# A change to a kernel

A Trainium2 kernel in raw Bass. Each change is traced through the code before it is run; then its result is given, and at the end why.

## The inputs

From the reference program:

~~~python
kernel_name = 'mk_flamingo_gated_d1_seqx_r8_f01f62'
~~~

The reference program's inputs, by name, type and shape:

~~~text
x: float32 [4, 256, 256]
fside_BxS2xS2_0: float32 [4, 256, 256]
ctx_1024: float32 [4, 256, 128]
g_xattn: float32 [1]
g_ffn: float32 [1]
L0_ffn_expert_wealth: float32 [8]
L0_ffn_conf_W: float32 [8, 256]
L0_ffn_conf_b: float32 [8]
L0_ffn_base_gate: float32 [256, 896]
L0_ffn_base_up: float32 [256, 896]
L0_ffn_base_down: float32 [896, 256]
L0_ffn_gate_A: float32 [8, 256, 64]
L0_ffn_gate_B: float32 [8, 64, 896]
L0_ffn_up_A: float32 [8, 256, 64]
L0_ffn_up_B: float32 [8, 64, 896]
L0_ffn_down_A: float32 [8, 896, 64]
L0_ffn_down_B: float32 [8, 64, 256]
~~~

## The kernel

This version passes the check below. Parts that the changes do not touch are left out, as marked.

~~~python
from contextlib import ExitStack
import concourse.bass as bass
from concourse import mybir
ALU = mybir.AluOpType
ACT = mybir.ActivationFunctionType
F32 = mybir.dt.float32
F32R = mybir.dt.float32r
I32 = mybir.dt.int32
U32 = mybir.dt.uint32
BF16 = mybir.dt.bfloat16
AX_X = mybir.AxisListType.X
P = 128
# ... lines 13 to 32 left out
def build(nc, x, fside, ctxw, g_xattn, g_ffn, wealth, conf_W, conf_b,
          base_gate, base_up, base_down, gate_A, gate_B, up_A, up_B, down_A, down_B, xn, gun, yg, out):
    NB, S, H = x.shape
    I2 = ctxw.shape[2]
    E, _, R = gate_A.shape
    I = base_gate.shape[1]
    ER = E * R
    SCALING = 16.0 / 64.0
    TB = S // P
    NT = NB * TB
# ... lines 43 to 45 left out
    NG = K * NT
# ... lines 47 to 49 left out
    PT = pair_tiles(PAIRS, G)
    assert yg.shape[0] == PAIRS + PT * P and GR == P and NG * P == 2 * NB * S
    assert PT % 2 == 1
    LATE = 2
    assert TB == 2 and HC == 2 and I2 == P and ER == 512 and IH <= 512 and fside.shape[1] == S
    stack = ExitStack()
    with stack:
# ... lines 57 to 62 left out
        xs_all = sb("x_resid", [P, NT, H])
# ... lines 64 to 73 left out
        dest = sb("dest", [P, PT], I32)
        tok = sb("tok", [P, PT], I32)
        mask = sb("mask", [P, G, GE])
        share = sb("share", [P, K, NT])
        warm = sb("warm", [P, 1])
        gates = sb("gates", [P, 2])
        latew = sb("latew", [P, LATE])
# ... lines 81 to 86 left out
        with part1:
            def s1(name, shape, dt=F32):
                return sb(name, shape, dt, part1)
            bst = s1("bst", [P, NT, 6])
            mv = s1("mv", [P, NT, 2])
            rstd = s1("rstd", [P, NT])
# ... lines 93 to 108 left out
            bst2 = s1("bst2", [P, NT, 6])
            mv2 = s1("mv2", [P, NT, 2])
            rstd2 = s1("rstd2", [P, NT])
# ... lines 112 to 117 left out
            bids = s1("bids", [P, NT, E])
            eq = s1("eq", [P, NT, E])
            pick = s1("pick", [P, K, NT, E])
# ... lines 121 to 149 left out
            best = s1("best", [P, 2, NT])
            key = s1("key", [P, NT])
            tiebreak = s1("tiebreak", [P, E])
            dif = s1("dif", [P, NT])
# ... lines 154 to 166 left out
                brow = sb("brow", [P, 3, I], F32, quant)
            quant = ExitStack()
            with quant:
# ... lines 170 to 173 left out
                lates = sb("lates", [P, NG, LATE], F32, quant)
                lateb = sb("lateb", [P, NG, 3, LATE], BF16, quant)
        part2 = ExitStack()
        with part2:
# ... lines 178 to 195 left out
            nil = raw[:, 0, 0:H]
            icount = raw[:, 2:4, :].rearrange("p a w -> p (a w)")[:, 0:NT * P].bitcast(I32)
            latet = s2("latet", [P, LATE])
            onehot = s2("onehot", [P, LATE, NT * P], F32R)
# ... lines 200 to 206 left out
        with part3:
            yr = sb("yr", [P, K, NT, H], F32, part3)
            y_hi = sb("y_hi", [P, LATE, H], F32R, part3)
            y_lo = sb("y_lo", [P, LATE, H], F32R, part3)
# ... lines 211 to 237 left out
        s_made, s_copied = sem("s_made"), sem("s_copied")
# ... lines 239 to 241 left out
        s_conf, s_resid, s_wlo2 = sem("s_conf"), sem("s_resid"), sem("s_wlo2")
# ... lines 243 to 263 left out
        s_prep, d_nil, s_onehot = sem("s_prep"), sem("d_nil"), sem("s_onehot")
# ... lines 265 to 294 left out
        CH_1 = len(chunks)
# ... lines 296 to 301 left out
        NCH = len(chunks)
        landed = []
        for n in range(NCH):
            landed.append((landed[n - RING] if n >= RING else 0) + 16 * len(chunks[n][0]))
        PRE = NT - 2
        def results(b, k):
            g0 = (k * NT + TB * b) * P
            return yg[g0:g0 + TB * P, :].rearrange("(t p) h -> p t h", p=P)
# ... lines 310 to 317 left out
        def at(i, n=1):
            return slice(i, i + n) if isinstance(i, int) else bass.ds(i, n)
# ... lines 320 to 336 left out
        def _(sp):
# ... lines 338 to 342 left out
            for n, (moves, _, _, _) in enumerate(chunks):
                if n >= RING:
                    sp.wait_ge(s_wlo, min(n - RING + 1, CH_1))
# ... lines 346 to 349 left out
            sp.wait_ge(d_nil, 16 * LATE)
            sp.wait_ge(d_y, 16 * (PT - LATE))
# ... lines 352 to 360 left out
        def _(pool):
# ... lines 362 to 368 left out
            g.affine_select(out=ident[:, :], in_=ident[:, :], compare_op=ALU.not_equal, fill=1.0, base=0,
                            pattern=[[-1, P]], channel_multiplier=1).then_inc(s_ident, 1)
# ... lines 371 to 374 left out
            g.affine_select(out=before[:, :], in_=before[:, :], compare_op=ALU.is_ge, fill=0.0, base=-1,
                            pattern=[[1, P]], channel_multiplier=-1).then_inc(s_before, 1)
# ... lines 377 to 381 left out
            g.iota(icol[:, :], pattern=[[1, P]], base=0, channel_multiplier=0).then_inc(s_iota, 1)
            g.iota(irow[:, :], pattern=[[1, 1]], base=0, channel_multiplier=1).then_inc(s_iota, 1)
            g.iota(ipad[:, :], pattern=[[P, PT]], base=PAIRS, channel_multiplier=1).then_inc(s_iota, 1)
            def split_lo(n):
                _, hi, lo, width = chunks[n]
                src = raw[:, n % RING, 0:width]
                if n >= CH_DA:
                    src = src.rearrange("p (c h) -> p c h", h=H)
                pool.wait_ge(s_whi, n + 1)
                g.tensor_tensor(lo, src, hi, ALU.subtract).then_inc(s_wlo, 1)
            lo_done = [0]
            def lo(count):
                for _ in range(count):
                    split_lo(lo_done[0])
                    lo_done[0] += 1
            pool.wait_ge(s_expo, 2)
            exponents = expo[:, :].unsqueeze(1).to_broadcast([P, HC, 2])
            def rstd_of(b):
                pool.wait_ge(s_var, b + 1)
                vs = mv[:, TB * b:TB * (b + 1), 1]
                g.tensor_scalar(vs, vs, LN_EPS, None, ALU.add).then_inc(s_eps, 1)
                pool.wait_ge(s_eps, b + 1)
                g.tensor_tensor(rstd[:, TB * b:TB * (b + 1)], vs, expo[:, 0:1].to_broadcast([P, TB]), ALU.pow).then_inc(s_rstd, 1)
            def roots(b):
                pool.wait_ge(s_ratio, b + 1)
                g.tensor_tensor(s_rs[:, b], ratio1[:, b, :].unsqueeze(2).to_broadcast([P, HC, 2]), exponents, ALU.pow).then_inc(s_srs, 1)
            def roots2(b):
                pool.wait_ge(s_ratio2, b + 1)
                g.tensor_tensor(s_rs2[:, b, :], ratio2[:, b:b + 1].to_broadcast([P, 2]), expo[:, :], ALU.pow).then_inc(s_srs2, 1)
            def rstd2_of(b):
                pool.wait_ge(s_var2, b + 1)
                vs = mv2[:, TB * b:TB * (b + 1), 1]
                g.tensor_scalar(vs, vs, LN_EPS, None, ALU.add).then_inc(s_eps2, 1)
                pool.wait_ge(s_eps2, b + 1)
                g.tensor_tensor(rstd2[:, TB * b:TB * (b + 1)], vs, expo[:, 0:1].to_broadcast([P, TB]), ALU.pow).then_inc(s_rstd2, 1)
            rstd_of(0)
            rstd_of(1)
            rstd_of(2)
            lo(1)
            roots(0)
            lo(4)
            roots(1)
            lo(1)
            roots(2)
            rstd_of(3)
            lo(5)
            roots2(0)
            roots(3)
            lo(3)
            roots2(1)
            lo(2)
            rstd2_of(0)
            lo(2)
            roots2(2)
            lo(1)
            roots2(3)
            lo(3)
            rstd2_of(1)
            lo(1)
            rstd2_of(2)
            lo(3)
            rstd2_of(3)
            lo(CH_P - lo_done[0])
            def gather(j):
                if j:
                    pool.wait_ge(s_xT, j)
                g.indirect_dma_start(out=xin[:, :], out_offset=None, in_=xn,
                                     in_offset=bass.IndirectOffsetOnAxis(ap=tok[:, j:j + 1], axis=0)).then_inc(d_xin, 16)
            def gather_base(j):
                if j >= 3:
                    pool.wait_ge(s_gadd, j - 2)
                    pool.wait_ge(s_uadd, j - 2)
                g.indirect_dma_start(out=bin_[:, (j + 1) % 2].rearrange("p a i -> p (a i)"), out_offset=None, in_=gun,
                                     in_offset=bass.IndirectOffsetOnAxis(ap=tok[:, j:j + 1], axis=0)).then_inc(d_bin[j % 2], 16)
            def scatter(j):
                pool.wait_ge(s_yc, j + 1)
                g.indirect_dma_start(out=yg, out_offset=bass.IndirectOffsetOnAxis(ap=dest[:, j:j + 1], axis=0),
                                     in_=yb[:, :], in_offset=None).then_inc(d_y, 16)
            pool.wait_ge(s_plan, 1)
            pool.wait_ge(d_xn, 16 * NB)
            pool.wait_ge(s_share, 3)
# ... lines 463 to 468 stand in the diff
                if g >= 2:
                    pool.wait_ge(s_turned, 2 * (g - 1))
                nc.gpsimd.tensor_copy(held_B[:, g % 2], pair_B(g, 0)).then_inc(s_held, 1)
            pool.wait_ge(s_direct, 1)
            gather_base(1)
            pool.wait_ge(s_direct, 2)
# ... lines 475 to 504 stand in the diff
                    late_onehot(j - 8)
            for b in range(NB):
                pool.wait_ge(s_out1, TB * (b + 1))
                pool.wait_ge(s_second, b + 1)
                bt = slice(TB * b, TB * (b + 1))
                g.tensor_tensor(xs_all[:, bt, :], xs_all[:, bt, :], yr[:, 1, bt, :], ALU.add).then_inc(s_both, 1)
        @block.scalar
        def _(act):
            a = nc.scalar
            wv = fside.rearrange("b (j p) h -> p b j h", p=P)
            cv = ctxw.rearrange("b (j p) h -> p b j h", p=P)
            a.dma_start(gin[:, 0:1], g_xattn.rearrange("(a e) -> a e", a=1).to_broadcast([P, 1])).then_inc(d_gates, 16)
            a.dma_start(gin[:, 1:2], g_ffn.rearrange("(a e) -> a e", a=1).to_broadcast([P, 1])).then_inc(d_gates, 16)
            for b in range(NB):
                a.dma_start(q1[:, b, 2:4, :], wv[:, b]).then_inc(d_w[b], 16)
            def split(count, end=CH_1):
                for _ in range(count):
                    if done[0] >= end:
                        break
                    n = done[0]
                    _, hi, _, width = chunks[n]
                    src = raw[:, n % RING, 0:width]
                    if n >= CH_DA:
                        src = src.rearrange("p (c h) -> p c h", h=H)
                    act.wait_ge(d_raw[n % RING], landed[n])
                    a.copy(hi, src).then_inc(s_whi, 1)
                    done[0] += 1
            done = [0]
            act.wait_ge(d_gates, 32)
            a.activation(gates[:, :], gin[:, :], ACT.Tanh).then_inc(s_gate, 1)
            act.wait_ge(s_ident, 1)
            act.wait_ge(s_gate, 1)
            a.activation(identg[:, :], ident[:, :], ACT.Copy, scale=gates[:, 0:1]).then_inc(s_identg, 1)
            act.wait_ge(s_expo, 2)
            a.activation(warm[:, :], expo[:, 1:2], ACT.Silu).then_inc(s_warm, 1)
            a.dma_start(cW[:, :], conf_W).then_inc(d_cW, 16)
            for b in range(NB):
                a.dma_start(q2[:, b, 2:4, :], cv[:, b]).then_inc(d_c[b], 16)
            a.dma_start(rows[:, 0, :], conf_b.rearrange("(a e) -> a e", a=1).to_broadcast([P, E])).then_inc(d_small, 16)
            a.dma_start(rows[:, 1, :], wealth.rearrange("(a e) -> a e", a=1).to_broadcast([P, E])).then_inc(d_small, 16)
            act.wait_ge(s_rounder, 2)
            def scale(b):
                act.wait_ge(s_inv1, b + 1)
                for i in range(4):
                    a.activation(q1[:, b, i, :], q1[:, b, i, :], ACT.Identity, scale=inv1[:, b, i:i + 1],
                                 bias=rounder[:, 0:1]).then_inc(s_scaled, 1)
            def q1T_out(b):
                if b >= 2:
                    act.wait_ge(s_mm1, b - 1)
                for w in range(2):
                    act.wait_ge(s_q1Tp, 2 * b + w + 1)
                    a.activation(q1T[:, b % 2, w].rearrange("p c s -> p (c s)"), A[b + 4 * w][:, :], ACT.Identity,
                                 bias=rounder[:, 1:2]).then_inc(s_q1T, 1)
            def w_row(b):
                act.wait_ge(s_wbc, b + 1)
                if b:
                    act.wait_ge(s_deq1, b)
                a.copy(rowb[:, 0, :], A[4 + b][:, 0:S]).then_inc(s_wrow, 1)
            def c_row(b):
                act.wait_ge(s_cbc, b + 1)
                if b:
                    act.wait_ge(s_deq2, b)
                a.copy(rowb[:, 1, :], A[4 + b][:, 0:S]).then_inc(s_crow, 1)
            def silu1(b):
                act.wait_ge(s_deq1, b + 1)
                a.activation(A[4 + b][:, 0:2 * I2].rearrange("p (j q) -> p j q", j=TB), hq[:, b % 2, :, 0:I2], ACT.Silu).then_inc(s_sg, 1)
            def scale2(b):
                act.wait_ge(s_inv2, b + 1)
                for i in range(4):
                    a.activation(q2[:, b, i, :], q2[:, b, i, :], ACT.Identity, scale=inv2[:, b, i:i + 1],
                                 bias=rounder[:, 0:1]).then_inc(s_scaled2, 1)
            def q2T_out(b):
                act.wait_ge(s_q2Tp, b + 1)
                if b >= 2:
                    act.wait_ge(s_mm2, b - 1)
                a.activation(q2T[:, b % 2].rearrange("p w s -> p (w s)"), A[4 + b][:, :], ACT.Identity,
                             bias=rounder[:, 1:2]).then_inc(s_q2T, 1)
            def resid(b):
                act.wait_ge(s_x2, TB * (b + 1))
                a.copy(xs_all[:, TB * b:TB * (b + 1), :].rearrange("p t h -> p (t h)"), A[b][:, :]).then_inc(s_resid, 1)
# ... lines 585 to 798 left out
            unit_out(4 * NT - 1)
            xa_out(1)
            split(NCH - CH_1, NCH)
            xa_hi(1)
            a.activation(warm[:, :], gates[:, 0:1], ACT.Silu).then_inc(s_warm, 1)
            for i in range(3):
                act.wait_ge(d_bn[i], 16 * len(range(i, 2 * NT, 3)))
# ... lines 806 to 813 left out
            def late_hi(j, source):
                i = j - (PT - LATE)
# ... lines 816 to 835 left out
        def _(dve):
# ... lines 837 to 1014 left out
            def row(r):
                return rows[:, r, :].unsqueeze(1).to_broadcast([P, NT, E])
            def per_tile(ap):
                return ap.unsqueeze(2).to_broadcast([P, NT, E])
            dve.wait_ge(s_conf, 1)
            dve.wait_ge(d_small, 32)
            v.tensor_tensor(bids[:, :, :], A[1][:, 0:NT * E].rearrange("p (t e) -> p t e", t=NT), row(0), ALU.add).then_inc(s_logit, 1)
            dve.wait_ge(s_sig, 1)
            dve.wait_ge(s_tiebreak, E)
            tiebreak_b = tiebreak[:, :].unsqueeze(1).to_broadcast([P, NT, E])
# ... lines 1025 to 1100 left out
            link(v.tensor_copy(dest[:, :], destf[:, :]))
            v.tensor_scalar(tok[:, :], dest[:, :], NT * P - 1, None, ALU.bitwise_and).then_inc(s_plan, 1)
# ... lines 1103 to 1105 left out
            link(v.tensor_tensor(lates[:, :, :], attile[:, :, PT - LATE:PT],
                                 share[:, :, :].rearrange("p k t -> p (k t)").unsqueeze(2).to_broadcast([P, NG, LATE]), ALU.mult))
# ... lines 1108 to 1122 left out
            for n in range(CH_P, CH_1 - 1):
                split_lo(n)
            dve.wait_ge(s_latep, 1)
            v.tensor_reduce(latew[:, :], A[6][:, 256:256 + 3 * LATE].rearrange("p (a i) -> p i a", a=3), AX_X, ALU.add).then_inc(s_latew, 1)
# ... lines 1127 to 1188 left out
            def late_lo(n):
                _, hi, lo, width = chunks[n]
                dve.wait_ge(s_whi, n + 1)
                v.tensor_tensor(lo, raw[:, n % RING, 0:width].rearrange("p (c h) -> p c h", h=H), hi, ALU.subtract).then_inc(s_wlo2, 1)
# ... lines 1193 to 1201 left out
            split_lo(CH_1 - 1)
            x_lo(1)
            for n in range(CH_1, NCH):
                late_lo(n)
            xa_lo(1)
            for i in range(3):
                dve.wait_ge(d_bn[i], 16 * len(range(i, 2 * NT, 3)))
# ... lines 1209 to 1217 left out
            def late_lo_rows(j, source):
                i = j - (PT - LATE)
# ... lines 1220 to 1244 left out
        def _(pe):
# ... lines 1246 to 1370 left out
            def base(t):
# ... lines 1372 to 1465 left out
            for g in range(NG):
                ins = m.matmul(A[6][:, 256:256 + 3 * LATE], atrow[:, g, :], lateb[:, g].rearrange("p a i -> p (a i)"),
# ... lines 1468 to 1496 left out
            def expand_B(j, gu, i, e, first=False):
                if i == 0:
                    pe.wait_ge(s_xalo, j + 1)
                    if first:
                        pe.wait_ge(s_wlo, CH_B)
                        pe.wait_ge(s_copied, 4 * NT - 1)
# ... lines 1503 to 1526 left out
            def down_products(j, chunks_, first=False):
                if chunks_[0] == 0:
                    pe.wait_ge(s_Wd, 2 * (j + 1))
                    if first:
                        pe.wait_ge(s_wlo2, NCH - CH_1)
# ... lines 1532 to 1612 left out
            unit(4 * NT - 1)
# ... lines 1614 to 1618 left out
            pe.wait_ge(s_copied, 4 * NT)
# ... lines 1620 to 1634 left out
            pe.wait_ge(s_onehot, LATE)
            for i in range(LATE):
                pe.wait_ge(s_ylo, i + 1)
                for b in range(NB):
                    for y in (y_hi, y_lo):
                        for t in range(TB):
                            q = (TB * b + t) * P
                            ins = m.matmul(late_bank(b)[:, t * H:(t + 1) * H], onehot[:, i, q:q + P], y[:, i, :],
                                           start=(i == 0 and t == 0 and y is y_hi), stop=(i == LATE - 1), skip_group_check=True)
                    if i == LATE - 1:
# ... lines 1645 to 1669 left out
~~~

## The check

Each version is built for the chip and then run in the instruction-level simulator with its race detector on. The run must end, and the outputs must be finite and agree with the reference within bounds. A version can fail by a data race, a semaphore race, a deadlock, NaN or inf, wrong values, a read of memory that it has not written, or a refusal by the build. The simulator fills memory that was never written with NaN and refuses most reads of bytes that still belong to an earlier tile.

## Change 1, to the kernel above

~~~diff
--- before.py
+++ after.py
@@ -463,6 +463,17 @@
             gather(0)
             gather(1)
             gather(2)
+            def late_prep():
+                pool.wait_ge(s_wlo2, NCH - CH_1)
+                g.memset(nil[:, :], 0.0).then_inc(s_prep, 1)
+                g.iota(icount[:, :], pattern=[[1, NT * P]], base=0, channel_multiplier=0).then_inc(s_prep, 1)
+                g.tensor_copy(latet[:, :], tok[:, PT - LATE:PT]).then_inc(s_prep, 1)
+            def late_rows():
+                pool.wait_ge(s_prep, 1)
+                for i in range(LATE):
+                    g.indirect_dma_start(out=yg, out_offset=bass.IndirectOffsetOnAxis(ap=dest[:, PT - LATE + i:PT - LATE + i + 1], axis=0),
+                                         in_=nil[:, :], in_offset=None).then_inc(d_nil, 16)
+            late_prep()
             for i in range(3):
                 pool.wait_ge(d_bn[i], 16 * len(range(i, 2 * NT, 3)))
             def hold_B(g):
@@ -475,30 +486,22 @@
             hold_B(0)
             gather_base(2)
             hold_B(1)
-            def late_rows():
-                pool.wait_ge(s_wlo2, NCH - CH_1)
-                g.memset(nil[:, :], 0.0).then_inc(s_prep, 1)
-                g.iota(icount[:, :], pattern=[[1, NT * P]], base=0, channel_multiplier=0).then_inc(s_prep, 1)
-                g.tensor_copy(latet[:, :], tok[:, PT - LATE:PT]).then_inc(s_prep, 1)
-                pool.wait_ge(s_prep, 1)
-                for i in range(LATE):
-                    g.indirect_dma_start(out=yg, out_offset=bass.IndirectOffsetOnAxis(ap=dest[:, PT - LATE + i:PT - LATE + i + 1], axis=0),
-                                         in_=nil[:, :], in_offset=None).then_inc(d_nil, 16)
             def late_onehot(i):
                 pool.wait_ge(s_prep, 3)
                 g.tensor_scalar(onehot[:, i, :], icount[:, :], latet[:, i:i + 1], None, ALU.is_equal).then_inc(s_onehot, 1)
             for j in range(3, PT + 4 - LATE):
                 if j < PT:
                     gather(j)
+                if j == 3:
+                    late_rows()
+                if j >= 4:
+                    scatter(j - 4)
                 if j - 1 < G:
                     hold_B(j - 1)
-                if j >= 4:
-                    scatter(j - 4)
                 if j < PT:
                     gather_base(j)
                 if j == G + 2:
                     g.tensor_copy(held_dB, pair_dB(0)).then_inc(s_held, 1)
-                    late_rows()
                 if j == 8:
                     pool.wait_ge(s_turned, 2 * G + 1)
                 if 8 <= j < 8 + LATE:
~~~

### Trace

1. The hunks in order.
   - Hunk 1 defines `late_prep()`: wait `s_wlo2`, memset `nil`, iota `icount`, copy `tok[:, PT-LATE:PT]` to `latet`, three `s_prep` increments. It defines `late_rows()` as two scatters of `nil` into `yg` on `d_nil`. `late_prep()` is called after `gather(2)` and before the `d_bn` waits.
   - Hunk 2 drops the old combined definition, calls `late_rows()` at `j == 3` instead of `j == G + 2`, and puts `scatter(j - 4)` ahead of `hold_B(j - 1)`. Buffers: `raw`, `latet`, `dest`, `tok`, `yg`, `yb`, `held_B`.

2. Constants. `rstd_of(0..3)` gives NB = 4; TB = 2, so NT = 8 and S = 256. NG*P = 2*NB*S gives NG = 16 and K = 2. `GR == P` with R = 64 (the last dimension of `L0_ffn_gate_A`) and ER = 512 gives GE = 2, E = 8, G = 4. Thus `hold_B(2)` is at j = 3, `hold_B(3)` at j = 4, `held_dB` at j = 6.

3. Can `pool.wait_ge(s_wlo2, NCH - CH_1)` block Pool for ever, now that `hold_B` and `gather_base` sit behind it? The increments come from `late_lo(n)` on DVE, which follows `split_lo(CH_1 - 1)` and `x_lo(1)` and precedes DVE's own `d_bn` wait. They need ACT's `split(NCH - CH_1, NCH)`, which follows `unit_out(4 * NT - 1)` and `xa_out(1)`, and also precedes ACT's `d_bn` wait. `gather(0)` to `gather(2)` are issued already, so tile 1's input is available. SP's late loads wait at most `s_wlo >= CH_1`, supplied before `late_lo`. No printed link on this chain uses `s_held` or `d_bin`. PE's order around `xa(1)` is left out; the printed chain closes.

4. Does `nil` or `icount` overwrite a `raw` slot still being read? `late_lo(n)` reads `raw[:, n % RING]` after `s_whi >= n + 1`, so ACT's read of that chunk is over too. The last `s_wlo2` increment stands behind every late reader, and the earlier ones are behind the refills through `s_wlo`. The wait moved along with the memset. `icount` is NT*P = 1024 int32 over two slots; `nil` is in slot 0, so they are disjoint. The memset and iota write SBUF, legal for GpSimd.

5. `latet` is a part2 tile and can lie on bytes of part1 or its `quant` stack. Is an old reader still live? `lateb` is read by the PE matmuls that lead to `s_latep`, and DVE waits `s_latep` before `late_lo`; `lates` is earlier. `tok` is complete by `s_plan`. A remaining possibility is a buffer feeding the DMAs counted by `d_bn`, since `late_prep` now runs before that wait. Its placement is in omitted lines, so no overlap can be shown. This remains a residual risk.

6. `s_prep`: memset gives 1, iota 2, copy 3, all from Pool in this order. `late_rows` waits 1 before reading `nil`; `late_onehot` waits 3 before reading `icount` and `latet`. The split leaves the writer of each name ahead of its first reader, with its wait. The Trainium skill's GPSIMD page warns that consecutive Pool instructions are no barrier between cores; the semaphore waits cover these reads.

7. The `nil` scatters at j = 3 write rows `dest[:, PT-LATE+i]`, while normal scatters use columns 0 to PT-LATE-1. The loop ends at j = PT+3-LATE, whose `scatter` index is PT-1-LATE. No column is shared. SP waits `d_nil` 16*LATE and `d_y` 16*(PT-LATE), so both totals still match: 2 and PT-2 DMAs.

8. Swap at j = 4: does `scatter(0)`, waiting `s_yc >= 1`, need `hold_B(3)`? Before it, groups 0 to 2 are held, and `gather_base(3)` at j = 3 has already required `s_gadd` and `s_uadd` of 1. So tile 0's gate and up results exist without group 3. Only tile 0's down product remains; whether PE waits for group 3 before it is left out. `hold_B(3)` needs only `s_turned >= 4`, groups 0 and 1. At j = 5 `hold_B` no longer occurs, so later trips are unaffected by the swap. At j = 6 `held_dB` already followed `scatter(2)`.

9. Does earlier issue disturb `xin` or `yb`? `gather(j)` keeps its `s_xT` wait and `scatter` its `s_yc` wait; `gather_base` keeps its adds. Nothing is lost there.

10. No printed line yields a fault. The riskiest new access is the early write of `nil` and `icount` in `raw`, closed by `pool.wait_ge(s_wlo2, NCH - CH_1)`. The residual risks are PE's hidden order at j = 4 (a hang) and the overlay under `latet` (a race). The forecast is a pass.

Verdict before the run: it passes the check (chance of passing: 66 in 100).

### Result

The version failed with a data race.

~~~text
RaceCondition: Single-core race (core 0)
WRITE(latet) without proper synchronization with prior op READ(brow) that updates d_bn0 to 96, but this WRITE only waited on d_bn0 >= 80. The prior op is SDMA packets on HWDGE queue of Activation (qActDynamicHW) engines 0,1,2,3,4,5,6,7,8,9,10,11,12,13,14,15 (#32 on engine 0).
Prior Instruction I-917 : ACT DMACopy wait:S[s_copied]>=32 out=[dt.float32@base_products_set+1606528:[[1792, 128], [1, 896]]] in=[dt.float32@brow_set:[[2688, 128], [1, 896]]] queue=qActDynamicHW mode=Copy oob_is_err=True cce_op=AluOpType.bypass single_packet=False ant_dge_precooked=True  update:S[d_bn0]+=16
Current Instruction I-319 :  PL TensorCopy out=[dt.float32@latet_set:[[2, 128], [1, 2]]] in=[dt.int32@tok_set+17:[[19, 128], [1, 2]]]  update:S[s_prep]++1
~~~

## Trying a fix

Step 5 left this open: `latet` lies on `brow`, whose sixth DMA on `d_bn0` makes 96, while Pool's copy, in the early `late_prep()`, had only 80 behind it. The copy must follow the `d_bn` waits; only it moves, into `late_rows`; the `raw` writes stay early.

~~~diff
--- before.py
+++ after.py
@@ -468,6 +468,6 @@
                 g.memset(nil[:, :], 0.0).then_inc(s_prep, 1)
                 g.iota(icount[:, :], pattern=[[1, NT * P]], base=0, channel_multiplier=0).then_inc(s_prep, 1)
+            def late_rows():
                 g.tensor_copy(latet[:, :], tok[:, PT - LATE:PT]).then_inc(s_prep, 1)
-            def late_rows():
                 pool.wait_ge(s_prep, 1)
                 for i in range(LATE):
~~~

At j = 3 all three `d_bn` totals have been waited for, so no DMA still reads `brow`. `s_prep` still rises to 3 in Pool's order, before `late_onehot` waits for it. No tile or semaphore is added. The remaining risk is the swap at j = 4: `scatter(0)` now precedes `hold_B(3)`, and PE's order there is left out, so a deadlock could have been hidden by the race. A pass is more likely. Chance of passing: 77 in 100.

The patched version passed the check.

The pass shows that copying `latet` behind the `d_bn` loop removes the reported race, and that the swap at j = 4 brings no deadlock here; the patched version was not run on a chip. The memset, the iota, the early `nil` scatters and the swap all stay. Given up is the early copy alone, which now also stands behind `hold_B(0)` and `hold_B(1)`. No other printed write needed the cure.

## Why change 1 failed

The deciding rule is the message's, and the Trainium skill's DMA page agrees: the full completion count, not a lower one, tells an engine that a DMA's accesses are over. Before the change, Pool's own `d_bn` loop stood ahead of the copy and gave that order; `s_wlo2` does not. A chip could therefore send a product row to `base_products` with overwritten values; whether the DMA is slow enough was not run.

The trace in hindsight. Step 5 went wrong. It named the right place, "a buffer feeding the DMAs counted by `d_bn`", then left it as a residual risk because "no overlap can be shown".

The printed `brow = sb("brow", [P, 3, I], F32, quant)` has three slots, matching the three `d_bn` semaphores. Its scope precedes part2, where `latet = s2("latet", [P, LATE])` lives. ACT and DVE wait on `d_bn` after their late-chunk work, and Pool, before the change, waited on it before it wrote `latet`. Those lines made the wait that the copy had been moved ahead of the prime suspect; exact addresses are not printed.

Step 3 had already established that the `s_wlo2` increments precede the `d_bn` waits on ACT and DVE, but used this only against deadlock. Step 10 then called the write of `nil` and `icount` the riskiest and forecast a pass. The hang left open in step 8 did not occur in the patched version, which keeps the same swap.

To carry over. When an on-chip write moves ahead of a wait on DMA completion, find the on-chip buffers those DMAs read or write and ask whether the written tile shares their bytes, as a tile of a later scope may. Check that the remaining wait implies the full completion count, not just that the DMA was issued.
